# A change to a kernel

A Trainium2 kernel in raw Bass. Each change is traced through the code before it is run; then its result is given, and at the end why.

## The inputs

The reference program's inputs, by name, type and shape:

~~~text
x: float32 [8, 1024, 128]
adj: int32 [1024, 1024]
L0_gnn_Wq: float32 [128, 128]
L0_gnn_bq: float32 [128]
L0_gnn_Wk: float32 [128, 128]
L0_gnn_bk: float32 [128]
L0_gnn_Wv: float32 [128, 128]
L0_gnn_bv: float32 [128]
L0_gnn_Wo: float32 [128, 128]
L0_gnn_bo: float32 [128]
L0_gnn_gamma: float32 [128]
L0_gnn_beta: float32 [128]
L0_ffn_gate_w: float32 [128, 8]
L0_ffn_gate_b: float32 [8]
L0_ffn_W1: float32 [8, 128, 256]
L0_ffn_b1: float32 [8, 256]
L0_ffn_W2: float32 [8, 256, 128]
L0_ffn_b2: float32 [8, 128]
~~~

## The kernel

This version passes the check below. Parts that the changes do not touch are left out, as marked.

~~~python
from contextlib import ExitStack
import concourse.bass as bass
from concourse import mybir
ALU = mybir.AluOpType
ACT = mybir.ActivationFunctionType
AX = mybir.AxisListType
F32 = mybir.dt.float32
F16 = mybir.dt.float16
BF16 = mybir.dt.bfloat16
I32 = mybir.dt.int32
U32 = mybir.dt.uint32
P = 128
WSCALE = 256.0
QKSCALE = 64.0
EPS = 1e-5
LIMIT = 10.0
RSQRT_MAGIC = float(0x5F3759DF - 0x400000)
NEWTON = 3
STAT_STEPS = 7 + 3 * NEWTON
def gnn_moe(nc, x, adj, Wq, bq, Wk, bk, Wv, bv, Wo, bo, gamma, beta, gate_w, gate_b, W1, b1, W2, b2, out):
    NB, N, D = x.shape
    T = N // P
    HEADS, DH = 4, 32
    E, _, HID = W1.shape
    KH = HID // P
    HALF = N // 2
    TH = T // 2
    STEPS = 2 * T
    STACKS = 8
    GROUP = 4
    GROUPS = STEPS // GROUP
    RING = 2 * GROUP
    DEPTH = 2
    LAG = GROUP + 5
    assert D == P and HEADS * DH == D and N == 1024 and HALF == 512 and KH == 2 and E == 8
    QSCALE = float(DH) ** -0.5
    SCORE = QKSCALE * QKSCALE
    ctx = ExitStack()
    with ctx:
        def sb(name, shape, dt):
            return ctx.enter_context(nc.sbuf_tensor(name, shape, dt))
        def sem(name):
            return ctx.enter_context(nc.semaphore(name))
# ... lines 44 to 79 left out
        gather = sb("gather", [P, 2, GROUP, DH], F32)
        prob_ring = sb("prob_ring", [P, 4 * HEADS * HALF], F32)
        probs = prob_ring[:, :].rearrange("p (r h n) -> p r h n", r=4, h=HEADS)
# ... lines 83 to 85 left out
        rinv = sb("rinv", [P, HALF // 2], F32)
# ... lines 87 to 104 left out
        def from_limit(first, *dims):
            size = 1
            for d in dims:
                size *= d
            flat = limit[:, :, :].rearrange("p t n -> p (t n)").bitcast(F32)[:, first:first + size]
            return flat.rearrange("p (a b) -> p a b", b=dims[-1]) if len(dims) == 2 else flat
        TILES = NB * T
        SPANS = (slice(0, TILES - T), slice(TILES - T, TILES))
# ... lines 113 to 118 left out
        x2T_hi = qstack[:, :, :, :].rearrange("p a h n -> p (a h n)").rearrange("p (c n) -> p c n", n=HALF)
        x2T_lo = kstack[:, :, :, :].rearrange("p a h n -> p (a h n)").rearrange("p (c n) -> p c n", n=HALF)
        cw_flat = xn[:, 2, 0:TH, :].rearrange("p t d -> p (t d)")
        cw_all = cw_flat.rearrange("p (t e) -> p t e", e=E)
        cw_chunks = cw_flat.rearrange("p (c t e) -> p c t e", t=TH, e=E)
        xn2 = xn[:, 0, :, :].rearrange("p (r t) d -> p r t d", t=TH)
        cw = sb("cw", [P, 2, TH, E], F32)
        cw_s = sb("cw_s", [P, 2, TH, E], F32)
        cwT = rspread[0:E, 0, :]
        score_ps = ctx.enter_context(nc.psum_tensor("score_ps", [P, 4, HALF], F32))
        sum_ps = ctx.enter_context(nc.psum_tensor("sum_ps", [P, 2, HALF], F32))
        side_ps = ctx.enter_context(nc.psum_tensor("side_ps", [P, 2, HALF], F32))
        den_ps = side_ps[:, 1, 0:HALF // 2]
        logits_ps = score_ps[:, 0, :].rearrange("p (c n) -> p c n", n=TH * E)
        qk_dram = nc.dram_tensor("qk_dram", (4, P, N), F16, kind="Internal").ap()
        den_dram = nc.dram_tensor("den_dram", (2, P, HALF // 2), F32, kind="Internal").ap()
        def side(i):
            return side_ps[:, i, :]
        def side_tiles(i):
            return side_ps[:, i, :].rearrange("p (t d) -> p t d", t=TH)
        consts_ready = sem("consts_ready")
        w_loaded = sem("w_loaded")
        rows_loaded = sem("rows_loaded")
        adj_loaded = [sem(f"adj_loaded{t}") for t in range(T)]
        ffn_w_loaded = sem("ffn_w_loaded")
# ... lines 144 to 168 left out
        clip_done = sem("clip_done")
        exp_done = sem("exp_done")
        ctx_done = sem("ctx_done")
        den_added = sem("den_added")
        ctx_copied = sem("ctx_copied")
        rinv_ready = sem("rinv_ready")
# ... lines 175 to 211 left out
        LAST = NB - 1
        CONSTS = 3 + E + 2 * GROUP + 2
        CHUNKS = 2 * NB
        MIDDLE = NB // 2
        GATE_OPS = 11
        BATCHES = (range(0, 1), range(1, NB - 4), range(NB - 4, NB))
        def wait(eng, s, value):
            if not isinstance(value, int) or value > 0:
                eng.wait_ge(s, value)
        def bodies(eng, body):
            body(0)
            with eng.Fori(0, (NB - 2) // 2) as i:
                body(2 * i + 1, 1)
                body(2 * i + 2, 0)
            body(LAST)
        def batches(body):
            for b in range(NB):
                body(b)
        out_v = out.rearrange("b (c t p) d -> b c p t d", c=2, t=TH)
        def from_all(v, b, t):
            return v.rearrange("p (b t) -> p b t", t=T)[:, b, t:t + 1]
        def x1_tiles(b):
            return x1[:, b, :].rearrange("p (t d) -> p t d", t=T)
        block = ctx.enter_context(nc.Block())
        @block.sync
        def _(sp):
            def load_x(i):
                first, end = BATCHES[i].start, BATCHES[i].stop
                sp.dma_start(x1[:, first:end, :].rearrange("p b (t d) -> p (b t) d", d=D),
                             x[first:end].rearrange("b (t p) d -> p (b t) d", p=P)).then_inc(x_loaded[i], 16)
# ... lines 242 to 261 left out
            def spread(b, i, steps=range(GROUP)):
                G = GROUPS * b + i
                if steps[0] == 0:
                    sp.wait_ge(rinv_ready, G + 1)
                    wait(sp, chunk_added, GROUP * G - GROUP + 1)
                    sp.dma_start(den_dram[i % 2], rinv[:]).then_inc(rinv_stored, 16)
                    sp.wait_ge(rinv_stored, 16 * G + 16)
                rows = den_dram[i % 2].rearrange("(h c j) q -> c j h q", h=HEADS, c=2)
                for j in steps:
                    if j:
                        wait(sp, chunk_added, GROUP * G - GROUP + j + 1)
                    for c in range(2):
                        sp.dma_start(rspread[:, j, c * (HALF // 2):(c + 1) * (HALF // 2)],
                                     rows[c, j].rearrange("h (o q) -> h o q", o=1).to_broadcast([HEADS, DH, HALF // 2])
                                     ).then_inc(rspread_loaded[j], 16)
            def store_parts(bb, i):
                for part, (ready, src) in enumerate(((qk_hi_ready, qk_hi), (qk_lo_ready, qk_lo))):
                    sp.wait_ge(ready, 4 * bb + 2 * i + 2)
                    sp.dma_start(qk_dram[2 * i + part].rearrange("p (c n) -> p c n", c=2),
                                 src[:, 2 * i:2 * i + 2, :]).then_inc(parts_stored, 16)
            def stack_parts(bb, par, i):
                sp.wait_ge(parts_stored, 64 * bb + 32 * i + 32)
                dst, order = ((qstack, (0, 0, 1, 1)), (kstack, (0, 1, 0, 1)))[i]
                for r, part in enumerate(order):
                    if r == 0:
                        wait(sp, qk_done, 2 * STEPS * (bb - 1))
                    sp.dma_start(dst[DH * r:DH * r + DH, par, :, :],
                                 qk_dram[2 * i + part].rearrange("(h d) n -> d h n", h=HEADS)).then_inc(stacked, 16)
            def body(b, par=None):
                par = b % 2 if par is None else par
                first, last = isinstance(b, int) and b == 0, isinstance(b, int) and b == LAST
                if not first:
                    spread(b - 1, GROUPS - 1)
                spread(b, 0, (0, 1))
                if not last:
                    store_parts(b + 1, 0)
                spread(b, 0, (2, 3))
                if first:
                    sp.wait_ge(ffn_step, 6)
                    load_x(2)
                if not last:
                    stack_parts(b + 1, 1 - par, 0)
                    store_parts(b + 1, 1)
                    stack_parts(b + 1, 1 - par, 1)
                spread(b, 1)
                spread(b, 2)
            batches(body)
            spread(LAST, GROUPS - 1)
            def store(b, half):
                sp.wait_ge(acc_done, E * (2 * b + half + 1))
                sp.dma_start(out_v[b, half], acc[:, half, :, :]).then_inc(stored[half], 16)
# ... lines 313 to 318 left out
        def _(pool):
            pool.memset(ident[:], 0.0).then_inc(consts_ready, 1)
            pool.memset(identb[:], 0.0).then_inc(consts_ready, 1)
            pool.memset(gather[:], 0.0).then_inc(consts_ready, 1)
            pool.memset(shift2[:], 0.0).then_inc(x1_ready, 1)
            pool.memset(neg_half[:], -0.5).then_inc(rstd2_ready, 1)
# ... lines 325 to 328 left out
            for c in range(2):
                for j in range(GROUP):
                    pool.memset(gather[:, c, j, (DH // 2) * c + j:(DH // 2) * (c + 1):GROUP], 1.0).then_inc(consts_ready, 1)
            for m in (ident, identb):
                pool.affine_select(out=m[:], in_=m[:], compare_op=ALU.not_equal, fill=1.0, base=0,
                                   pattern=[[-1, P]], channel_multiplier=1).then_inc(consts_ready, 1)
            def add_beta(bb):
                pool.wait_ge(xn_ready, 2 * bb + 2)
                pool.tensor_tensor(x1_tiles(bb), x1_tiles(bb), rows_bc[:, 2:3, :].to_broadcast([P, T, P]),
                                   ALU.add).then_inc(x_beta_ready, 1)
            def normalise(b, s):
                g, k, half = STEPS * b + s, s % T, s // T
                n = 2 * b + half
                pool.wait_ge(ctx_copied, g + 1)
                pool.wait_ge(rspread_loaded[s % GROUP], 32 * (GROUPS * b + s // GROUP + 1))
                fresh, by = ctx_sb[:, s % RING, :], rspread[:, s % GROUP, :]
                if k == 0:
                    wait(pool, chunk_added, g)
                    pool.tensor_tensor(ctx_acc[:], fresh, by, ALU.mult).then_inc(chunk_added, 1)
                else:
                    pool.wait_ge(chunk_added, g)
                    pool.tensor_tensor(fresh, fresh, by, ALU.mult).then_inc(scaled_ready, 1)
                    pool.wait_ge(scaled_ready, (T - 1) * n + k)
                    if k == T - 1:
                        wait(pool, wo_done, n - 1)
                    pool.tensor_tensor(ctxT[:, half, :] if k == T - 1 else ctx_acc[:], ctx_acc[:], fresh,
                                       ALU.add).then_inc(chunk_added, 1)
            def post_root(n):
                pool.wait_ge(moments2_ready, n + 1)
                wait(pool, y_ready, n - 1)
                pool.tensor_scalar(rstd2[:, n % 2, :], moments2[:, n % 2, :, 1], EPS, 1.0, ALU.add,
                                   ALU.mult).then_inc(rstd2_ready, 1)
                pool.tensor_scalar(shift2[:, n % 2, :], moments2[:, n % 2, :, 0], -1.0, 1.0, ALU.mult, ALU.mult)
                pool.wait_ge(rstd2_ready, 2 * n + 2)
                pool.tensor_tensor(rstd2[:, n % 2, :], rstd2[:, n % 2, :], neg_half[:], ALU.pow).then_inc(rstd2_ready, 1)
                pool.wait_ge(rstd2_ready, 2 * n + 3)
                pool.tensor_tensor(shift2[:, n % 2, :], shift2[:, n % 2, :], rstd2[:, n % 2, :],
                                   ALU.mult).then_inc(shift2_ready, 1)
            def post_final(b, half):
                n = 2 * b + half
                pool.wait_ge(x_beta_ready, b + 1)
                pool.wait_ge(y_ready, n + 1)
                pool.tensor_tensor(res[:, half, :, :], res[:, half, :, :], rows_bc[:, 1:2, :].to_broadcast([P, TH, P]),
                                   ALU.mult).then_inc(y_scaled, 1)
                pool.wait_ge(y_scaled, n + 1)
                x1_half = x1[:, b, half * HALF:half * HALF + HALF].rearrange("p (t d) -> p t d", t=TH)
                pool.tensor_tensor(x1_half, res[:, half, :, :], x1_half, ALU.add).then_inc(x1_ready, 1)
# ... lines 376 to 382 left out
            def split_ffn(n, hi, lo):
                pool.wait_ge(ffn_w_loaded, 16 * 2)
                pool.tensor_scalar(w_raw[n], w_raw[n], WSCALE, 1.0, ALU.mult, ALU.mult).then_inc(ffn_step, 1)
                pool.wait_ge(ffn_step, 3 * n + 1)
                pool.tensor_scalar(hi, w_raw[n], 1.0, 1.0, ALU.mult, ALU.mult).then_inc(ffn_step, 1)
                pool.wait_ge(ffn_step, 3 * n + 2)
                pool.tensor_tensor(lo, w_raw[n], hi, ALU.subtract).then_inc(ffn_step, 1)
            def body(b, par=None):
                par = b % 2 if par is None else par
                first, last = isinstance(b, int) and b == 0, isinstance(b, int) and b == LAST
                second = isinstance(b, int) and b == 1
                for s in range(STEPS):
                    if s == 0 and not first and not second:
                        post_root(2 * b - 3)
                    if s == 12 and not first:
                        post_root(2 * b - 2)
                    if s >= LAG:
                        normalise(b, s - LAG)
                    elif not first:
                        normalise(b - 1, s - LAG + STEPS)
                    if s == 6 and not first and not second:
                        post_final(b - 2, 1)
                    if s == 14 and not first:
                        post_final(b - 1, 0)
                    if s == 9 and not last:
                        add_beta(b + 1)
                    if s == 0 and first:
                        split_ffn(0, w1_hi[:, :, :].rearrange("p e h -> p (e h)"),
                                  w1_lo[:, :, :].rearrange("p e h -> p (e h)"))
                    if s == 4 and first:
                        split_ffn(1, w2_hi[:, :, :, :].rearrange("p e k d -> p (e k d)"),
                                  w2_lo[:, :, :, :].rearrange("p e k d -> p (e k d)"))
            batches(body)
# ... lines 416 to 427 left out
            def hid_low(c, u):
                for k in range(KH):
                    pool.wait_ge(hid_hi_ready, 2 * (E * c + u) + k + 1)
                    pool.tensor_tensor(hid_lo[:, u % 4, k, :], hid[:, u % 4, k, :], hid_hi[:, u % 4, k, :],
                                       ALU.subtract).then_inc(hid_lo_ready, 1)
            def body_b(b, par=None):
                for half in range(2):
                    for u in range(E):
                        hid_low(2 * b + half, u)
            bodies(pool, body_b)
        @block.scalar
        def _(act):
# ... lines 440 to 446 left out
            act.activation(qk_bias[:, 0:1], side(1)[:, E * KH:E * KH + 1], ACT.Copy, scale=QKSCALE * QSCALE)
            act.activation(qk_bias[:, 1:2], side(1)[:, E * KH + 1:E * KH + 2], ACT.Copy, scale=QKSCALE).then_inc(w_split, 1)
            act.activation(bv_total[:], side(1)[:, E * KH + 2:E * KH + 3], ACT.Copy, scale=float(T)).then_inc(w_split, 1)
            def prep_xn(bb, tiles):
                if tiles[0] == 0:
                    act.wait_ge(shift_ready, min(bb, 2) + 1)
                    wait(act, res_ready, 2 * (bb - 2))
                for t in tiles:
                    ins = act.activation(xn[:, bb % 3, t, :], x1_tiles(bb)[:, t, :], ACT.Identity,
                                         bias=from_all(shift[:, :], bb, t), scale=from_all(rstd[:, :], bb, t))
                    if t % TH == TH - 1:
                        ins.then_inc(xn_ready, 1)
            def post_y(n, tiles):
                if tiles[0] == 0:
                    act.wait_ge(shift2_ready, n + 1)
                for t in tiles:
                    ins = act.activation(res[:, n % 2, t, :], res[:, n % 2, t, :], ACT.Identity,
                                         bias=shift2[:, n % 2, t:t + 1], scale=rstd2[:, n % 2, t:t + 1])
                if tiles[-1] == TH - 1:
                    ins.then_inc(y_ready, 1)
            def xT_high(bb, c, bank=0):
                act.wait_ge(xT_done, 2 * bb + c + 1)
                act.activation(xT_hi[:, c, :], side(bank), ACT.Copy).then_inc(xT_hi_ready, 1)
            def qk_high(bb, i, bank=0):
                act.wait_ge(qk_proj_done, 4 * bb + i + 1)
                wait(act, parts_stored, 64 * (bb - 1) + 32 * (i // 2 + 1))
                act.activation(qk_hi[:, i, :], side(bank), ACT.Identity,
                               bias=qk_bias[:, i // 2:i // 2 + 1]).then_inc(qk_hi_ready, 1)
            def store_parts(bb, i):
                for part, (ready, src) in enumerate(((qk_hi_ready, qk_hi), (qk_lo_ready, qk_lo))):
                    act.wait_ge(ready, 4 * bb + 2 * i + 2)
                    act.dma_start(qk_dram[2 * i + part].rearrange("p (c n) -> p c n", c=2),
                                  src[:, 2 * i:2 * i + 2, :]).then_inc(parts_stored, 16)
            def stack_parts(bb, par, i):
                both = isinstance(bb, int) and bb == 0
                act.wait_ge(parts_stored, 64 * bb + (64 if both else 32 * i + 32))
                dst, order = ((qstack, (0, 0, 1, 1)), (kstack, (0, 1, 0, 1)))[i]
                for r, part in enumerate(order):
                    if r == 0:
                        wait(act, qk_done, 2 * STEPS * (bb - 1))
                    act.dma_start(dst[DH * r:DH * r + DH, par, :, :],
                                  qk_dram[2 * i + part].rearrange("(h d) n -> d h n", h=HEADS)).then_inc(stacked, 16)
            def v_copy(bb, par, c, bank=0):
                act.wait_ge(v_proj_done, 2 * bb + c + 1)
                act.activation(v_sb[:, par, c * TH:c * TH + TH, :], side_tiles(bank), ACT.Copy,
                               scale=1.0 / WSCALE).then_inc(v_ready, 1)
            def ctx_copy(b, s):
                g = STEPS * b + s
                act.wait_ge(ctx_done, g + 1)
                wait(act, chunk_added, g - RING + 1)
                act.activation(ctx_sb[:, s % RING, :], sum_ps[:, s % 2, :], ACT.Copy).then_inc(ctx_copied, 1)
            act.wait_ge(w_split, 5)
            prep_xn(0, range(T))
            for c in range(2):
                xT_high(0, c, c)
            for i in range(4):
                qk_high(0, i, i % 2)
            for c in range(2):
                v_copy(0, 0, c, c)
            for i in range(2):
                store_parts(0, i)
            for k in range(T):
                if k == 3:
                    for i in range(2):
                        stack_parts(0, 0, i)
                act.wait_ge(mask_turned, k + 1)
                act.activation(limit[:, k, :], side(k % 2).bitcast(BF16), ACT.Copy,
                               bias=-LIMIT * SCORE).then_inc(limit_ready, 1)
            def exp(b, s):
                for u in range(2):
                    act.wait_ge(clip_done, 2 * STEPS * b + 2 * s + u + 1)
                    act.activation(probs[:, s % 4, 2 * u:2 * u + 2, :], probs[:, s % 4, 2 * u:2 * u + 2, :],
                                   ACT.Exp, scale=1.0 / SCORE).then_inc(exp_done, 1)
                    if u == 0:
                        if s > DEPTH:
                            ctx_copy(b, s - DEPTH - 1)
                        elif not (isinstance(b, int) and b == 0):
                            ctx_copy(b - 1, s - DEPTH - 1 + STEPS)
            def body(b, par=None):
                par = b % 2 if par is None else par
                first, last = isinstance(b, int) and b == 0, isinstance(b, int) and b == LAST
                second = isinstance(b, int) and b == 1
                for s in range(STEPS):
                    exp(b, s)
                    if not last:
                        if s in (0, 1, 2):
                            prep_xn(b + 1, (range(0, 3), range(3, 6), range(6, T))[s])
                        if s in (2, 3):
                            xT_high(b + 1, s - 2)
                        if s in (4, 5, 6, 7):
                            qk_high(b + 1, s - 4)
                        if s in (10, 11):
                            v_copy(b + 1, 1 - par, s - 10)
                    if s in (4, 5) and not first and not second:
                        post_y(2 * b - 3, (range(0, 2), range(2, TH))[s - 4])
                    if s in (12, 13) and not first:
                        post_y(2 * b - 2, (range(0, 2), range(2, TH))[s - 12])
            batches(body)
            for s in range(STEPS - DEPTH - 1, STEPS):
                ctx_copy(LAST, s)
            post_y(2 * LAST - 1, range(TH))
            post_y(2 * LAST, range(TH))
            def xn2_even(b):
                wait(act, x2T_done, 2 * b - 1)
                for t in range(TH):
                    ins = act.activation(xn2[:, 0, t, :], x1_tiles(b)[:, t, :], ACT.Identity,
                                         bias=from_all(shift_b, b, t), scale=from_all(rstd_b, b, t))
                ins.then_inc(xn2_even_ready, 1)
            def x2T_high(b, half):
                c = 2 * b + half
                act.wait_ge(x2T_done, c + 1)
                act.activation(x2T_hi[:, c, :], sum_ps[:, half, :], ACT.Copy).then_inc(x2T_hi_ready, 1)
            def gate_weights(c, half):
                wait(act, acc_done, E * (c - 1))
                act.activation(cw[:, half, :, :], cw_chunks[:, c, :, :], ACT.Copy)
                act.activation(cw_s[:, half, :, :], cw_chunks[:, c, :, :], ACT.Copy,
                               scale=1.0 / WSCALE).then_inc(cw_copied, 1)
            def cwT_copy(c):
                act.wait_ge(cwT_done, c + 1)
                wait(act, b2_done, c)
                act.activation(cwT, side(1)[0:E, :], ACT.Copy).then_inc(cwT_ready, 1)
            def gelu(c, u):
                n = E * c + u
                for k in range(KH):
                    act.wait_ge(z_done, 2 * n + k + 1)
                    if k == 0:
                        wait(act, hid_lo_ready, 2 * (n - 3))
                    act.activation(hid[:, u % 4, k, :], score_ps[:, 2 * (u % 2) + k, :], ACT.Gelu,
                                   bias=vec[:, KH * u + k:KH * u + k + 1], scale=1.0 / WSCALE).then_inc(gelu_done, 1)
            def body_b(b, par=None):
                for half in range(2):
                    c = 2 * b + half
                    final = half == 1 and isinstance(b, int) and b == LAST
                    for u in range(E):
                        gelu(c, u)
                        if u == 2 and not final:
                            gate_weights(c + 1, 1 - half)
                        if u == 4 and not final:
                            cwT_copy(c + 1)
            def turn_high(b):
                x2T_high(b, 0)
                if not (isinstance(b, int) and b >= LAST - 1):
                    xn2_even(b + 1)
                x2T_high(b, 1)
            def gate_exps(i):
                act.wait_ge(gate_dve, GATE_OPS * i + 3)
                act.activation(logit[:, SPANS[i], :], logit[:, SPANS[i], :], ACT.Exp).then_inc(gate_exp, 1)
            act.wait_ge(b_shift_ready, 1)
            xn2_even(0)
# ... lines 596 to 612 left out
        def _(dve):
# ... lines 614 to 649 left out
            def batches_at(i):
                return BATCHES[2].start if i == 2 else 0
            def prep_stats(i, batches):
                dve.wait_ge(x_loaded[i], 16)
                for bb in batches:
                    for t in range(T):
                        ins = dve.bn_stats(stats[:, (bb - batches_at(i)) * T + t, :], x1_tiles(bb)[:, t, :])
                if batches[-1] == BATCHES[i][-1]:
                    ins.then_inc(norm_step, 1)
            def prep_rsqrt(i):
                span = slice(BATCHES[i].start * T, BATCHES[i].stop * T)
                for part in range(6):
                    rsqrt(part, i, span.stop - span.start, stats[:, span.start - batches_at(i) * T:span.stop - batches_at(i) * T, :], mean[:, span], msq[:, span],
                          var_e[:, span], rstd[:, span], shift[:, span], norm_step, shift_ready)
            def xT_low(bb, c, bank=0):
                dve.wait_ge(xT_hi_ready, 2 * bb + c + 1)
                dve.tensor_tensor(xT_lo[:, c, :], side(bank), xT_hi[:, c, :], ALU.subtract).then_inc(xT_lo_ready, 1)
            def qk_low(bb, i, bank=0):
                dve.wait_ge(qk_hi_ready, 4 * bb + i + 1)
                dve.scalar_tensor_tensor(out=qk_lo[:, i, :], in0=side(bank), scalar=qk_bias[:, i // 2:i // 2 + 1],
                                         in1=qk_hi[:, i, :], op0=ALU.add, op1=ALU.subtract).then_inc(qk_lo_ready, 1)
            def clip(b, s, u):
                dve.wait_ge(qk_done, 2 * STEPS * b + 2 * s + u + 1)
                if u == 0:
                    wait(dve, ctx_done, STEPS * b + s - 3)
                    wait(dve, den_added, STEPS * b + s - 3)
                k, half = s % T, s // T
                dve.scalar_tensor_tensor(
                    out=probs[:, s % 4, 2 * u:2 * u + 2, :], in0=score_ps[:, 2 * u:2 * u + 2, :], scalar=-LIMIT * SCORE,
                    in1=limit[:, k:k + 1, half * HALF:half * HALF + HALF].to_broadcast([P, 2, HALF]),
                    op0=ALU.max, op1=ALU.min).then_inc(clip_done, 1)
            def invert(b, i):
                G = GROUPS * b + i
                dve.wait_ge(den_added, GROUP * (G + 1))
                wait(dve, rinv_stored, 16 * G)
                dve.reciprocal(rinv[:], den_ps).then_inc(rinv_ready, 1)
            def post_res(b, half):
                n = 2 * b + half
                dve.wait_ge(wo_done, n + 1)
                wait(dve, x1_ready, n)
                dve.tensor_tensor(res[:, half, :, :], side_tiles(0), xn[:, b % 3, half * TH:half * TH + TH, :],
                                  ALU.add).then_inc(res_ready, 1)
            def post_stats(n):
                dve.wait_ge(res_ready, n + 1)
                wait(dve, moments2_ready, n)
                for t in range(TH):
                    ins = dve.bn_stats(stats2[:, t, :], res[:, n % 2, t, :])
                ins.then_inc(stats2_done, 1)
            def post_moments(n):
                dve.wait_ge(stats2_done, n + 1)
                wait(dve, shift2_ready, n - 1)
                for t in range(TH):
                    ins = dve.bn_aggr(moments2[:, n % 2, t, :], stats2[:, t, :])
                ins.then_inc(moments2_ready, 1)
            prep_stats(0, BATCHES[0])
            prep_rsqrt(0)
            dve.wait_ge(w_split, 2)
            for i, scale in enumerate((QKSCALE * QSCALE, QKSCALE, WSCALE)):
# ... lines 708 to 714 left out
            for t in range(T):
                dve.wait_ge(adj_loaded[t], 16)
                dve.tensor_scalar(mask20[:, t, :, :], adj_raw[t].rearrange("p (k q) -> p k q", k=T), 0.0, 2 * LIMIT * SCORE,
                                  ALU.not_equal, ALU.mult).then_inc(mask_made, 1)
            prep_stats(1, BATCHES[1])
            prep_rsqrt(1)
            dve.wait_ge(rows_loaded, 16 * 6)
            dve.wait_ge(bo_done, 1)
# ... lines 723 to 725 left out
            dve.wait_ge(bo_step, 3)
            dve.tensor_tensor(bo_parts[:, 1, :], bo_sum[:], bo_parts[:, 0, :], ALU.subtract).then_inc(bo_step, 1)
            def body(b, par=None):
                par = b % 2 if par is None else par
                first, last = isinstance(b, int) and b == 0, isinstance(b, int) and b == LAST
                second = isinstance(b, int) and b == 1
                for s in range(STEPS):
                    if first and s < T:
                        dve.wait_ge(limit_ready, s + 1)
                    if first and s == 0:
                        dve.wait_ge(mask_turned, T)
                    clip(b, s, 0)
                    if s % GROUP == 2:
                        if s > GROUP:
                            invert(b, s // GROUP - 1)
                        elif not first:
                            invert(b - 1, GROUPS - 1)
                    if not first:
                        if s == 11:
                            post_moments(2 * b - 2)
                        if s == 15:
                            post_moments(2 * b - 1)
                    clip(b, s, 1)
                    if first and s in (9, 10, 11, 13):
                        i = (9, 10, 11, 13).index(s)
                        prep_stats(2, BATCHES[2][i:i + 1])
                    if first and s == 14:
                        prep_rsqrt(2)
                    if not last:
                        if s in (3, 4):
                            xT_low(b + 1, s - 3)
                        if s in (5, 6, 7, 8):
                            qk_low(b + 1, s - 5)
                    if not first:
                        if s in (9, 14):
                            post_res(b - 1, s // 14)
                        if s in (10, 14):
                            post_stats(2 * b - 2 + s // 14)
            batches(body)
            invert(LAST, GROUPS - 1)
            post_res(LAST, 0)
            post_stats(2 * LAST)
            post_moments(2 * LAST)
            def x1_half(b, half):
                return x1[:, b, half * HALF:half * HALF + HALF].rearrange("p (t d) -> p t d", t=TH)
            def xn2_odd(b):
                wait(dve, x2T_done, 2 * b)
                for t in range(TH):
                    ins = dve.tensor_scalar(xn2[:, 1, t, :], x1_tiles(b)[:, TH + t, :], from_all(mean_b, b, TH + t),
                                            from_all(rstd_b, b, TH + t), ALU.add, ALU.mult)
                ins.then_inc(xn2_odd_ready, 1)
            def x2T_low(b, half):
                c = 2 * b + half
                dve.wait_ge(x2T_hi_ready, c + 1)
                dve.tensor_tensor(x2T_lo[:, c, :], sum_ps[:, half, :], x2T_hi[:, c, :], ALU.subtract).then_inc(x2T_lo_ready, 1)
            def b_stats(i, batches):
                for b in batches:
                    for t in range(T):
                        ins = dve.bn_stats(stats_b[:, b * T + t, :], x1_tiles(b)[:, t, :])
                ins.then_inc(b_norm_step, 1)
                span = SPANS[i]
                for part in range(6):
                    rsqrt(part, i, span.stop - span.start, stats_b[:, span, :], mean_b[:, span], msq_b[:, span],
                          var_b[:, span], rstd_b[:, span], shift_b[:, span], b_norm_step, b_shift_ready)
            def gate(i, chunks):
# ... lines 791 to 794 left out
                def per_tile(v):
                    return v.rearrange("p (t o) -> p t o", o=1).to_broadcast([P, n, E])
# ... lines 797 to 807 left out
                dve.wait_ge(gate_dve, at + 4)
                dve.reciprocal(total, total).then_inc(gate_dve, 1)
                dve.wait_ge(gate_dve, at + 5)
                dve.tensor_tensor(prob, z, per_tile(total), ALU.mult).then_inc(gate_dve, 1)
# ... lines 812 to 827 left out
                dve.wait_ge(gate_dve, at + 10)
                dve.tensor_tensor(first, first, second, ALU.add).then_inc(gate_dve, 1)
                dve.wait_ge(gate_dve, at + 11)
                dve.tensor_tensor(cw_all[:, span, :], first, prob, ALU.mult).then_inc(cw_ready, 1)
            def b_start(b, half):
                c = 2 * b + half
                dve.wait_ge(b2_done, c + 1)
                wait(dve, stored[half], 16 * b)
                dve.tensor_tensor(acc[:, half, :, :], side_tiles(0), x1_half(b, half), ALU.add).then_inc(acc_start, 1)
            def hid_high(c, u):
                n = E * c + u
                wait(dve, y_done, n - 3)
                for k in range(KH):
                    dve.wait_ge(gelu_done, 2 * n + k + 1)
                    dve.tensor_copy(hid_hi[:, u % 4, k, :], hid[:, u % 4, k, :]).then_inc(hid_hi_ready, 1)
            def add_up(c, half, u):
                n = E * c + u
                dve.wait_ge(y_done, n + 1)
                if u == 0:
                    dve.wait_ge(acc_start, c + 1)
                else:
                    dve.wait_ge(acc_done, n)
                for t in range(TH):
                    ins = dve.scalar_tensor_tensor(out=acc[:, half, t, :], in0=sum_ps[:, u % 2, t * P:t * P + P],
                                                   scalar=cw_s[:, half, t, u:u + 1], in1=acc[:, half, t, :],
                                                   op0=ALU.mult, op1=ALU.add)
                ins.then_inc(acc_done, 1)
            def body_b(b, par=None):
                for half in range(2):
                    c = 2 * b + half
                    nb, nh = (b, 1) if half == 0 else (b + 1, 0)
                    final = half == 1 and isinstance(b, int) and b == LAST
                    for u in range(E):
                        hid_high(c, u)
                        if not (u == 0 and half == 0 and isinstance(b, int) and b == 0):
                            pc, ph, pu = (c, half, u - 1) if u else (c - 1, 1 - half, E - 1)
                            add_up(pc, ph, pu)
                        if u == 7 and not final:
                            b_start(nb, nh)
            dve.wait_ge(x1_ready, 2 * LAST + 1)
            dve.wait_ge(exp_done, 2 * STEPS * NB)
            dve.wait_ge(den_added, STEPS * NB)
            dve.wait_ge(ctx_done, STEPS * NB)
            b_stats(0, range(LAST))
            def turn_low(b):
                x2T_low(b, 0)
                if not (isinstance(b, int) and b >= LAST - 1):
                    xn2_odd(b + 1)
                x2T_low(b, 1)
# ... lines 877 to 898 left out
        def _(pe):
            def turn(dst, src, idn):
                return pe.transpose(dst, src, idn)
            def three(dst, a_hi, a_lo, b_hi, b_lo):
                pe.matmul(dst, a_hi, b_hi, start=True, stop=False)
                pe.matmul(dst, a_hi, b_lo, start=False, stop=False)
                return pe.matmul(dst, a_lo, b_hi, start=False, stop=True)
# ... lines 906 to 912 left out
            def xT(bb, c, bank=0):
                pe.wait_ge(xn_ready, 2 * bb + c + 1)
                for t in range(TH):
                    ins = turn(side_tiles(bank)[:, t, :], xn[:, bb % 3, c * TH + t, :], ident[:])
                ins.then_inc(xT_done, 1)
            def qk_proj(bb, i, bank=0):
                c = i % 2
                pe.wait_ge(xT_lo_ready, 2 * bb + c + 1)
                three(side(bank), wqkv_hi[:, i // 2, :], wqkv_lo[:, i // 2, :], xT_hi[:, c, :],
                      xT_lo[:, c, :]).then_inc(qk_proj_done, 1)
            def v_proj(bb, c, bank=0):
                for t in range(TH):
                    ins = three(side_tiles(bank)[:, t, :], xT_hi[:, c, t * P:t * P + P], xT_lo[:, c, t * P:t * P + P],
                                wqkv_hi[:, 2, :], wqkv_lo[:, 2, :])
                ins.then_inc(v_proj_done, 1)
            def scores(b, par, s, u):
                k, half = s % T, s // T
                if s == 0 and u == 0:
                    pe.wait_ge(stacked, 16 * STACKS * (b + 1))
                wait(pe, clip_done, 2 * STEPS * b + 2 * s + u - 1)
                for h in (2 * u, 2 * u + 1):
                    ins = pe.matmul(score_ps[:, h, :], kstack[:, par, h, k * P:k * P + P],
                                    qstack[:, par, h, half * HALF:half * HALF + HALF], start=True, stop=True)
                ins.then_inc(qk_done, 1)
            def contexts(b, par, s):
                k, g = s % T, STEPS * b + s
                if s == 0:
                    pe.wait_ge(v_ready, 2 * b + 2)
                pe.wait_ge(exp_done, 2 * g + 2)
                wait(pe, ctx_copied, g - 1)
                for h in range(HEADS):
                    head = slice(DH * h, DH * h + DH)
                    ins = pe.matmul(sum_ps[head, s % 2, :], v_sb[:, par, k, head], probs[:, s % 4, h, :],
                                    start=True, stop=True, tile_position=(0, DH * h))
                ins.then_inc(ctx_done, 1)
            def denominators(b, s):
                j = s % GROUP
                if j == 0:
                    wait(pe, rinv_ready, GROUPS * b + s // GROUP)
                for c in range(2):
                    for h in range(HEADS):
                        ins = pe.matmul(den_ps[DH * h:DH * h + DH, :], gather[:, c, j, :],
                                        probs[:, s % 4, h, c * (HALF // 2):(c + 1) * (HALF // 2)],
                                        start=(j == 0 and c == 0), stop=(j == GROUP - 1 and c == 1),
                                        tile_position=(0, DH * h))
                ins.then_inc(den_added, 1)
            def wo(n):
                for i in range(2):
                    pe.matmul(side_tiles(0), ones_row[:], bo_parts[:, i:i + 1, :].to_broadcast([1, TH, P]),
                              start=(i == 0), stop=False)
                pe.wait_ge(chunk_added, T * (n + 1))
                for t in range(TH):
                    ins = pe.matmul(side_tiles(0)[:, t, :], ctxT[:, n % 2, t * P:t * P + P], woT[:], start=False,
                                    stop=(t == TH - 1))
                ins.then_inc(wo_done, 1)
# ... lines 968 to 980 left out
            for k in range(T):
                if k < 2:
                    pe.wait_ge(v_ready, k + 1)
                else:
                    pe.wait_ge(limit_ready, k - 1)
                for t in range(T):
                    ins = turn(side(k % 2).bitcast(BF16)[:, t * P:t * P + P], mask20[:, t, k, :], identb[:])
                ins.then_inc(mask_turned, 1)
            scores(0, 0, 0, 0)
            scores(0, 0, 0, 1)
            def body(b, par=None):
                par = b % 2 if par is None else par
                first, last = isinstance(b, int) and b == 0, isinstance(b, int) and b == LAST
                m, n, bb = 2 * b - 1, 2 * b, b + 1
                def next_scores(s, u):
                    if s + 1 < STEPS:
                        scores(b, par, s + 1, u)
                    elif not last:
                        scores(b + 1, 1 - par, 0, u)
                for s in range(STEPS):
                    next_scores(s, 0)
                    if s >= DEPTH:
                        contexts(b, par, s - DEPTH)
                    elif not first:
                        contexts(b - 1, 1 - par, s - DEPTH + STEPS)
                    next_scores(s, 1)
                    if s >= DEPTH:
                        denominators(b, s - DEPTH)
                    elif not first:
                        denominators(b - 1, s - DEPTH + STEPS)
                    if s == 0 and first:
                        pe.wait_ge(limit_ready, T)
                    if not last:
                        if s == 2:
                            wait(pe, res_ready, m - 1)
                            xT(bb, 0)
                        if s == 3:
                            pe.wait_ge(xT_lo_ready, 2 * bb + 1)
                            xT(bb, 1)
                        if s in (4, 5, 6, 7):
                            if s == 4:
                                pe.wait_ge(xT_lo_ready, 2 * bb + 2)
                            else:
                                pe.wait_ge(qk_lo_ready, 4 * bb + s - 4)
                            qk_proj(bb, s - 4)
                    if s == 8 and not first:
                        if not last:
                            pe.wait_ge(qk_lo_ready, 4 * bb + 4)
                        else:
                            pe.wait_ge(res_ready, m - 1)
                        wo(n - 2)
                    if s == 10 and not last:
                        if first:
                            pe.wait_ge(qk_lo_ready, 4 * bb + 4)
                        else:
                            pe.wait_ge(res_ready, m)
                        v_proj(bb, 0)
                    if s == 11 and not last:
                        pe.wait_ge(v_ready, 2 * bb + 1)
                        v_proj(bb, 1)
                    if s == 13 and not first:
                        if last:
                            pe.wait_ge(res_ready, m)
                        else:
                            pe.wait_ge(v_ready, 2 * bb + 2)
                        wo(m)
            batches(body)
            for s in range(STEPS - DEPTH, STEPS):
                contexts(LAST, LAST % 2, s)
                denominators(LAST, s)
            pe.wait_ge(res_ready, 2 * LAST)
            wo(2 * LAST)
            def x2T(b, half):
                c = 2 * b + half
                pe.wait_ge((xn2_even_ready, xn2_odd_ready)[half], b + 1)
                wait(pe, x2T_lo_ready, c - 1)
                for t in range(TH):
                    ins = turn(sum_ps[:, half, t * P:t * P + P], xn2[:, half, t, :], ident[:])
                ins.then_inc(x2T_done, 1)
            def gate(c):
                pe.wait_ge(x2T_lo_ready, c + 1)
                for t in range(TH):
                    ins = three(logits_ps[:, c, t * E:t * E + E], x2T_hi[:, c, t * P:t * P + P],
                                x2T_lo[:, c, t * P:t * P + P], gate_hi[:], gate_lo[:])
                ins.then_inc(gate_done, 1)
            def turn_cw(c, half):
                pe.wait_ge(cw_copied, c + 1)
                wait(pe, cwT_ready, c)
                for t in range(TH):
                    ins = turn(side(1)[0:E, t * P:t * P + P], cw[:, half, t, :], ident[:])
                ins.then_inc(cwT_done, 1)
            def weighted_b2(c):
                pe.wait_ge(cwT_ready, c + 1)
                wait(pe, acc_start, c)
                for t in range(TH):
                    ins = pe.matmul(side_tiles(0)[:, t, :], cwT[:, t * P:t * P + P], b2_sb[:], start=True, stop=True)
                ins.then_inc(b2_done, 1)
            def hidden(c, u):
                n = E * c + u
                wait(pe, gelu_done, 2 * n - 2)
                for k in range(KH):
                    three(score_ps[:, 2 * (u % 2) + k, :], w1_hi[:, u, k * P:k * P + P], w1_lo[:, u, k * P:k * P + P],
                          x2T_hi[:, c, :], x2T_lo[:, c, :]).then_inc(z_done, 1)
            def second(c, u):
                n = E * c + u
                pe.wait_ge(hid_lo_ready, 2 * n + 2)
# ... lines 1087 to 1096 left out
            pe.wait_ge(ctx_copied, STEPS * NB)
            pe.wait_ge(clip_done, 2 * STEPS * NB)
            pe.wait_ge(gate_step, 3)
            pe.wait_ge(ffn_step, 6)
            def turn_rows(b):
                x2T(b, 0)
                x2T(b, 1)
                if not (isinstance(b, int) and b == 0):
                    gate(2 * b - 2)
                    gate(2 * b - 1)
# ... lines 1107 to 1142 left out
_INS = ["x", "adj", "L0_gnn_Wq", "L0_gnn_bq", "L0_gnn_Wk", "L0_gnn_bk", "L0_gnn_Wv", "L0_gnn_bv", "L0_gnn_Wo",
        "L0_gnn_bo", "L0_gnn_gamma", "L0_gnn_beta", "L0_ffn_gate_w", "L0_ffn_gate_b", "L0_ffn_W1", "L0_ffn_b1",
        "L0_ffn_W2", "L0_ffn_b2"]
def kernel(**inputs):
# ... lines 1147 to 1151 left out
    for name in _INS:
        a = np.ascontiguousarray(inputs[name])
        arrays[f"in_{name}"] = a
        args.append(nc.dram_tensor(f"in_{name}", a.shape, mybir.dt.from_np(a.dtype), kind="ExternalInput").ap())
    out = nc.dram_tensor("out_x", inputs["x"].shape, F32, kind="ExternalOutput").ap()
# ... lines 1157 to 1160 left out
~~~

## The check

Each version is built for the chip and then run in the instruction-level simulator with its race detector on. The run must end, and the outputs must be finite and agree with the reference within bounds. A version can fail by a data race, a semaphore race, a deadlock, NaN or inf, wrong values, a read of memory that it has not written, or a refusal by the build. The simulator fills memory that was never written with NaN and refuses most reads of bytes that still belong to an earlier tile.

## Change 1, to the kernel above

~~~diff
--- before.py
+++ after.py
@@ -128,7 +128,7 @@
         score_ps = ctx.enter_context(nc.psum_tensor("score_ps", [P, 4, HALF], F32))
         sum_ps = ctx.enter_context(nc.psum_tensor("sum_ps", [P, 2, HALF], F32))
         side_ps = ctx.enter_context(nc.psum_tensor("side_ps", [P, 2, HALF], F32))
-        den_ps = side_ps[:, 1, 0:HALF // 2]
+        den_ps = side_ps[:, 1, :].rearrange("p (r n) -> p r n", r=2)
         logits_ps = score_ps[:, 0, :].rearrange("p (c n) -> p c n", n=TH * E)
         qk_dram = nc.dram_tensor("qk_dram", (4, P, N), F16, kind="Internal").ap()
         den_dram = nc.dram_tensor("den_dram", (2, P, HALF // 2), F32, kind="Internal").ap()
@@ -400,7 +400,7 @@
                         normalise(b, s - LAG)
                     elif not first:
                         normalise(b - 1, s - LAG + STEPS)
-                    if s == 6 and not first and not second:
+                    if s == 5 and not first and not second:
                         post_final(b - 2, 1)
                     if s == 14 and not first:
                         post_final(b - 1, 0)
@@ -537,8 +537,8 @@
                             qk_high(b + 1, s - 4)
                         if s in (10, 11):
                             v_copy(b + 1, 1 - par, s - 10)
-                    if s in (4, 5) and not first and not second:
-                        post_y(2 * b - 3, (range(0, 2), range(2, TH))[s - 4])
+                    if s == 3 and not first and not second:
+                        post_y(2 * b - 3, range(TH))
                     if s in (12, 13) and not first:
                         post_y(2 * b - 2, (range(0, 2), range(2, TH))[s - 12])
             batches(body)
@@ -682,7 +682,7 @@
                 G = GROUPS * b + i
                 dve.wait_ge(den_added, GROUP * (G + 1))
                 wait(dve, rinv_stored, 16 * G)
-                dve.reciprocal(rinv[:], den_ps).then_inc(rinv_ready, 1)
+                dve.reciprocal(rinv[:], den_ps[:, i % 2, :]).then_inc(rinv_ready, 1)
             def post_res(b, half):
                 n = 2 * b + half
                 dve.wait_ge(wo_done, n + 1)
@@ -735,32 +735,29 @@
                     if first and s == 0:
                         dve.wait_ge(mask_turned, T)
                     clip(b, s, 0)
-                    if s % GROUP == 2:
-                        if s > GROUP:
-                            invert(b, s // GROUP - 1)
-                        elif not first:
-                            invert(b - 1, GROUPS - 1)
-                    if not first:
-                        if s == 11:
-                            post_moments(2 * b - 2)
-                        if s == 15:
-                            post_moments(2 * b - 1)
-                    clip(b, s, 1)
-                    if first and s in (9, 10, 11, 13):
-                        i = (9, 10, 11, 13).index(s)
-                        prep_stats(2, BATCHES[2][i:i + 1])
-                    if first and s == 14:
-                        prep_rsqrt(2)
                     if not last:
                         if s in (3, 4):
                             xT_low(b + 1, s - 3)
                         if s in (5, 6, 7, 8):
                             qk_low(b + 1, s - 5)
                     if not first:
-                        if s in (9, 14):
-                            post_res(b - 1, s // 14)
+                        if s in (9, 13):
+                            post_res(b - 1, s // 13)
                         if s in (10, 14):
                             post_stats(2 * b - 2 + s // 14)
+                        if s in (11, 15):
+                            post_moments(2 * b - 2 + s // 15)
+                    clip(b, s, 1)
+                    if s % GROUP == 2:
+                        if s > GROUP:
+                            invert(b, s // GROUP - 1)
+                        elif not first:
+                            invert(b - 1, GROUPS - 1)
+                    if first and s in (9, 10, 11, 13):
+                        i = (9, 10, 11, 13).index(s)
+                        prep_stats(2, BATCHES[2][i:i + 1])
+                    if first and s == 14:
+                        prep_rsqrt(2)
             batches(body)
             invert(LAST, GROUPS - 1)
             post_res(LAST, 0)
@@ -948,10 +945,10 @@
             def denominators(b, s):
                 j = s % GROUP
                 if j == 0:
-                    wait(pe, rinv_ready, GROUPS * b + s // GROUP)
+                    wait(pe, rinv_ready, GROUPS * b + s // GROUP - 1)
                 for c in range(2):
                     for h in range(HEADS):
-                        ins = pe.matmul(den_ps[DH * h:DH * h + DH, :], gather[:, c, j, :],
+                        ins = pe.matmul(den_ps[DH * h:DH * h + DH, (s // GROUP) % 2, :], gather[:, c, j, :],
                                         probs[:, s % 4, h, c * (HALF // 2):(c + 1) * (HALF // 2)],
                                         start=(j == 0 and c == 0), stop=(j == GROUP - 1 and c == 1),
                                         tile_position=(0, DH * h))
@@ -1003,11 +1000,6 @@
                         contexts(b, par, s - DEPTH)
                     elif not first:
                         contexts(b - 1, 1 - par, s - DEPTH + STEPS)
-                    next_scores(s, 1)
-                    if s >= DEPTH:
-                        denominators(b, s - DEPTH)
-                    elif not first:
-                        denominators(b - 1, s - DEPTH + STEPS)
                     if s == 0 and first:
                         pe.wait_ge(limit_ready, T)
                     if not last:
@@ -1038,12 +1030,17 @@
                     if s == 11 and not last:
                         pe.wait_ge(v_ready, 2 * bb + 1)
                         v_proj(bb, 1)
-                    if s == 13 and not first:
+                    if s == 12 and not first:
                         if last:
                             pe.wait_ge(res_ready, m)
                         else:
                             pe.wait_ge(v_ready, 2 * bb + 2)
                         wo(m)
+                    next_scores(s, 1)
+                    if s >= DEPTH:
+                        denominators(b, s - DEPTH)
+                    elif not first:
+                        denominators(b - 1, s - DEPTH + STEPS)
             batches(body)
             for s in range(STEPS - DEPTH, STEPS):
                 contexts(LAST, LAST % 2, s)
~~~

### Trace

1. Hunks, in order.
 - `den_ps` grows from columns 0 to 255 of `side_ps` bank 1 to all 512, viewed as [P, 2, 256].
 - Pool: `post_final(b - 2, 1)` moves from s == 6 to s == 5 (`y_ready`, `x1_ready`, `res`, `x1`).
 - ACT: `post_y(2b-3)` becomes one call at s == 3 instead of two at 4 and 5 (`shift2_ready`, `y_ready`).
 - DVE: `invert` reads `den_ps[:, i % 2, :]`.
 - DVE body: `xT_low`, `qk_low`, `post_res`, `post_stats` and `post_moments` go before `clip(b, s, 1)`; `invert` goes after it; the second `post_res` moves from 14 to 13.
 - PE `denominators`: the wait on `rinv_ready` drops by one, and the output goes to half `(s // GROUP) % 2`.
 - PE body: `next_scores(s, 1)` and `denominators` move to the end of the step; the second `wo` moves from 13 to 12.

2. Shapes and halves. `side_ps[:, 1, :]` is 512 fp32, one 2 KiB bank, and `r=2` gives two runs of 256. `den_ps[DH*h:DH*h+DH, r, :]` is [32, 256], the shape of the `probs` slice. With GROUPS = 4, `i % 2` equals `G % 2`, and `(s // GROUP) % 2` is the same index: s = 0..3 gives 0, 4..7 gives 1, 12..15 gives 1. Writer and reader agree. `rinv` is [P, 256]. The operands are legal.

3. Does the accumulation survive sharing the bank? `start=(j == 0 and c == 0)` is issued once per head, and each head has its own 32-partition quadrant. A start clears the written bits of the whole bank in that quadrant. Group G+1 starts only after all matmuls of group G were issued, and the Trainium skill (PSUM page) states that matmuls complete in program order and that a start clears bits, not data. Group G's finished sums stay intact. No wrong value arises here.

4. Are the bytes of a half reused too early? Group G+2 writes the half of G. Its j = 0 wait is `rinv_ready >= (G+2) - 1 = G+1`, and `invert` G brings `rinv_ready` to G+1. So by byte address the overwrite is ordered.

5. Is the bank itself still kept to one engine at a time? Take b = 0, G = 0. `invert(0, 0)` runs on DVE at s == 6, after `clip(0, 6, 1)`, with `dve.wait_ge(den_added, 4)`. PE meets that count with `denominators(0, 3)` at its s = 5.
 The next write to bank 1 is `denominators(0, 4)` at PE s = 6. Its j is 0, and its wait is `GROUPS * 0 + 1 - 1 = 0`, which the `wait` helper drops.
 What stands before it on PE at s = 6: `scores(7, 0)` with `clip_done >= 13`, `contexts(4)` with `exp_done >= 10`, `qk_proj`, then `scores(7, 1)` with `clip_done >= 2*7 + 1 - 1 = 14`. The 14th increment is `clip(0, 6, 1)`, which DVE issues before `invert`, not after it. Nothing here waits for the reciprocal.

6. Does an indirect path order them? `contexts(4)` waits only on ACT's `exp(4)` and an old `ctx_copied`. `qk_proj(1, 2)` at s = 6 waits on `qk_lo_ready >= 4 + 2 = 6`, met by `qk_low(1, 1)`, DVE work of s = 6 before `clip(6, 1)`. The remaining wait is `rinv_ready`, now one lower. In the other direction `invert` waits for `den_added >= 4`, which does not hold back the fifth. So the reciprocal reads bank 1, partitions 0 to 127, columns 0 to 255, while PE may write bank 1, columns 256 to 511, in the same quadrants.

7. Middle and last trips. For b = 1, G = 4: `invert(1, 0)` at s = 6 needs `den_added >= 20`; `denominators(1, 4)` waits `rinv_ready >= 4`, met by `invert` G = 3 at s = 2. Again `invert` G = 4 is unordered with group 5. For the last batch, `invert(LAST, 2)` at s = 14 stands beside `denominators(LAST, 12)` at PE s = 14, whose wait is `4*LAST + 2`, one short of that inverse. Before the change the wait was `GROUPS * b + s // GROUP`, which required the previous inverse to be done and kept the engines apart.

8. What the collision means. The PSUM page states that a TensorE write and a VectorE read on the same bank and quadrant at once raise `PSUM_COLLISION`, disjoint columns included, and asks for a guard by bank × quadrant. The two halves share one bank, so splitting by columns buys no separation. Timing makes overlap likely: both sides are released by `clip(6, 1)`, DVE directly into a 256-column PSUM read and PE after two score matmuls.

9. Could the moved blocks stop the run? DVE s = 3: `xT_low(b+1, 0)` needs `xT_high` at ACT s = 2, after `exp(2)`, whose `clip(2, 1)` is past. DVE s = 4: `xT_low(.., 1)` needs ACT s = 3, after `exp(3)`; `clip(3, 1)` is past. PE `qk_proj` at s = 4 waits for that `xT_low` before `scores(5, 1)`, and the `scores(4, 1)` it follows was issued at s = 3. `qk_low(.., 3)` at s = 8 needs ACT s = 7 and PE s = 7. Each dependency points to an earlier step.

10. `wo(2b-1)` at PE s = 12 waits `v_ready >= 2*bb + 2`, from `v_copy` at ACT s = 11, after `exp(11)`; `scores(11, 1)` was issued at s = 10. Its `chunk_added >= 16b` is met by `normalise(b-1, 15)` at Pool s = 8. `post_res(b-1, 1)` at DVE s = 13 follows `clip(13, 0)`, whose `scores(13, 0)` precedes `wo` on PE at s = 12. Its `x1_ready >= 2b - 1` counts the `shift2` memset plus 2b-2 `post_final`s, the last being `post_final(b-2, 1)` at Pool s = 5. No cycle.

11. `post_y(2b-3)` at ACT s = 3 waits `shift2_ready >= 2b-2`, given by `post_root(2b-3)` at Pool s = 0, fed by `post_moments` in the previous body at s = 15. `post_final(b-2, 1)` waits `y_ready >= 2b-2`, which this `post_y` raises. Pool's preceding `normalise(b-1, 12)` needs `invert(b-1, 3)` at DVE s = 2, past `clip(2, 1)`. All are met.

12. Upper half on first use: `mask_turned` transposes wrote all of `side(1)`, and PE waits `limit_ready >= T` at s = 0 before `denominators(0, 0)` at s = 2. That closes it. The omitted lines of `gate` and `second` do not bear on the finding.

13. Weighing. Deadlock, stale data and wrong accumulation close. What stays open is the unordered pair of `dve.reciprocal(rinv[:], den_ps[:, i % 2, :])` and the next group's matmuls in PSUM bank 1, from b = 0, s = 6 onward in every group. The byte ranges are disjoint, so the forecast rests on the check counting a bank conflict as a race. The forecast is a data race through that bank.

Verdict before the run: it fails with a data race (chance of passing: 17 in 100).

### Result

The version failed with a data race.

~~~text
PsumBankConflict: PSUM bank conflict (core 0): PE WRITE(side_ps) and the earlier DVE READ(side_ps) both use PSUM bank 7, partitions 0-31, and nothing orders them: the earlier instruction is DVE instruction #109 and engine PE is only synchronized with DVE instructions through #108.
Prior Instruction I-4674 : DVE Reciprocal wait:S[den_added]>=4 out=[dt.float32@rinv_set:[[256, 128], [1, 256]]] in=[dt.float32@side_ps_set+512:[[1024, 128], [1, 256]]]  update:S[rinv_ready]++1
Current Instruction I-7782 :  PE Matmult out=[dt.float32@side_ps_set+768:[[1024, 32], [1, 256]]] in=[dt.float32@prob_ring_set:[[8192, 128], [1, 256]], dt.float32@gather_set:[[256, 128], [1, 32]]] start_tensor_calc=True stop_tensor_calc=False tile_size=(128, 32) tile_position=(0, 0) 
~~~

## Trying a fix

Steps 5 and 6 found it: I-4674 is `invert(0, 0)` with `den_added` >= 4, reading columns 0-255 of bank 7; I-7782 is group 1's first matmul, at +768. The lowered `rinv_ready` wait omits DVE #109. All eight PSUM banks are taken, so the full count must return.

~~~diff
--- before.py
+++ after.py
@@ -946,5 +946,5 @@
                 j = s % GROUP
                 if j == 0:
-                    wait(pe, rinv_ready, GROUPS * b + s // GROUP - 1)
+                    wait(pe, rinv_ready, GROUPS * b + s // GROUP)
                 for c in range(2):
                     for h in range(HEADS):
~~~

Each group's first matmul again follows the previous group's reciprocal, so the bank has one user at a time. The risk is a cycle, since `invert` now follows `clip(b, s, 1)`. At s = 2, 6, 10 and 14 that clip needs `scores(s, 1)` and the inverse needs `den_added`, both issued by PE at s - 1 or before, so none appears. The moved `post_y`, `post_final` and `wo` could still hide a second fault, though their counts close. Chance of passing: 90 in 100.

The patched version passed the check.

The pass confirms that the full count of `rinv_ready` cures the fault, with no deadlock in the simulator; the patched version was not run on a chip. The two halves stay in use, but the overlap of one group's reciprocal with the next group's matmuls is given up. "so the full count must return" is too strong: `invert` moved back before `clip(b, s, 1)` would be ordered through `clip_done` by `scores(s + 1, 1)`; no run tried that.

## Why change 1 failed

PE and DVE may not use one PSUM bank and quadrant unordered, even at disjoint columns; the message and the PSUM page of the Trainium skill both give this rule. Before the change two links protected the bank: the full `rinv_ready` count, and `clip_done`, since `invert` stood before `clip(b, s, 1)` and `denominators` after `next_scores(s, 1)`. The change removed both.

A chip would be harmed where the two overlap (not run): the page says that such a write and read raise `PSUM_COLLISION` and can return wrong data.

The trace in hindsight. The forecast was right, and steps 5 and 6 decided it. Step 6 says "The remaining wait is `rinv_ready`", but `qk_proj(1, 2)` also waits `xT_lo_ready` >= 3. `xT_low(1, 0)` at DVE s = 3 meets that, so the finding stands. Step 13 says "onward in every group", but the last group of `LAST` has no following denominators group. The result settles step 13's doubt: disjoint byte ranges do count as a bank conflict. The patched version ran to its end with the moved blocks in place, which agrees with steps 9 to 11, though no run tested each move alone. Three smaller slips change nothing. Step 1 lists `post_moments` among the blocks that go before `clip(b, s, 1)`, but it already stood there. Step 2 gives the [32, 256] output the shape of the `probs` slice, which is [128, 256]; only the 256 columns match, and the 32 partitions come from the 32 columns of `gather[:, c, j, :]`. Step 9 ends with "Each dependency points to an earlier step", but `qk_proj` at PE s = 4 waits for `xT_low` at DVE s = 4, the same step.

To carry over. When an accumulator is double-buffered by columns inside one PSUM bank and the producer's wait is relaxed by one, check that the other engine's read is still ordered with the next write of that bank and quadrant. Look also for a read moved behind the increment that used to order it.
